# A change to a kernel

A Trainium2 kernel in raw Bass. Each change is traced through the code before it is run; then its result is given, and at the end why.

## The inputs

From the reference program:

~~~python
kernel_name = 'mk_decoder_preln_d2_seqx_r4_7da46f'
~~~

The reference program's inputs, by name, type and shape:

~~~text
x: float32 [2, 1024, 256]
ctx_1024: float32 [2, 154, 256]
mask_BxSxS2_bk1: bool [2, 1024, 154]
L0_attn_Wq: float32 [256, 512]
L0_attn_Wk: float32 [256, 1024]
L0_attn_Wv: float32 [256, 512]
L0_attn_Wb: float32 [256, 8]
L0_attn_Wa: float32 [256, 4]
L0_attn_Wg: float32 [256, 256]
L0_attn_Wo: float32 [256, 256]
L0_attn_A_log: float32 [4]
L0_attn_dt_bias: float32 [4]
L0_attn_wq_conv: float32 [512, 4]
L0_attn_wk_conv: float32 [1024, 4]
L0_attn_wv_conv: float32 [512, 4]
L0_attn_o_norm_weight: float32 [64]
L0_xattn_Wq: float32 [1024, 256]
L0_xattn_bq: float32 [1024]
L0_xattn_Wkv: float32 [2048, 256]
L0_xattn_bkv: float32 [2048]
L0_xattn_Wo: float32 [256, 1024]
L0_xattn_bo: float32 [256]
L0_ffn_Wg: float32 [256, 8]
L0_ffn_W1: float32 [8, 256, 1024]
L0_ffn_b1: float32 [8, 1024]
L0_ffn_W2: float32 [8, 1024, 256]
L0_ffn_b2: float32 [8, 256]
L1_attn_Wqkv: float32 [768, 256]
L1_attn_Wproj: float32 [256, 256]
L1_attn_bproj: float32 [256]
L1_xattn_Wq: float32 [256, 256]
L1_xattn_bq: float32 [256]
L1_xattn_Wk: float32 [256, 256]
L1_xattn_bk: float32 [256]
L1_xattn_Wv: float32 [256, 256]
L1_xattn_bv: float32 [256]
L1_xattn_Wo: float32 [256, 256]
L1_xattn_bo: float32 [256]
L1_ffn_gate_w: float32 [32, 256]
L1_ffn_gate_bias: float32 [32]
L1_ffn_expert_gate: float32 [32, 128, 256]
L1_ffn_expert_up: float32 [32, 128, 256]
L1_ffn_expert_down: float32 [32, 256, 128]
L1_ffn_shared_gate: float32 [256, 256]
L1_ffn_shared_up: float32 [256, 256]
L1_ffn_shared_down: float32 [256, 256]
~~~

## The kernel

This version passes the check below. Parts that the changes do not touch are left out, as marked.

~~~python
from contextlib import ExitStack
import numpy as np
import concourse.bass as bass
from concourse import mybir
F32 = mybir.dt.float32
F32R = mybir.dt.float32r
BF16 = mybir.dt.bfloat16
I32 = mybir.dt.int32
U8 = mybir.dt.uint8
ALU = mybir.AluOpType
ACT = mybir.ActivationFunctionType
AX = mybir.AxisListType.X
P = 128
B, T, D = 2, 1024, 256
NT = B * T // P
TB = T // P
# ... lines 17 to 22 left out
R = P // B
CT = R // NH
NC = T // CT
NB = 8
BT_ = T // NB
CB = BT_ // CT
NCH = (H * DK + NH * H * DK + NH * H * DV) // P
LEVELS = [1, 2, 4, 8, 16, 32]
XH, XD = 16, 64
NE0, FF, CAP = 8, 1024, 512
DIGIT = 3
AH, AD, WIN = 16, 16, 128
NE1, TOPK, NG, TOPG, FI, RSCALE = 32, 8, 4, 2, 128, 2.5
NSH = 2
NB4, EB = 8, 4
SMALL, BIG = 2 * P, 4 * P
NBIG, NSMALL = 11, 9
RW = 292
def constant_arrays():
# ... lines 42 to 68 left out
    at, n = {}, 0
    for k, a in c.items():
        at[k] = (n, a.shape[1])
# ... lines 72 to 80 left out
    ids = np.stack([np.repeat(P * np.arange(NT)[None], P, 0), np.repeat(p[:, None], NT, 1)], 2)
# ... lines 82 to 84 left out
    def __init__(self, sem, n=0):
        self.sem, self.n, self.at = sem, n, {}
    def mark(self, *step):
        self.n += 1
        self.at[step] = self.n
class Bank:
    def __init__(self, ap, filled, emptied):
        self.ap, self.filled, self.emptied, self.n, self.at = ap, filled, emptied, 0, {}
    def turn(self, *step):
        self.n += 1
        self.at[step] = self.n
class Engine:
    def __init__(self, e, own):
        self.e, self.own, self.n, self.known = e, own, 0, {}
    def wait_ge(self, sem, value):
        if value > self.known.get(id(sem), 0):
            self.e.wait_ge(sem, value)
            self.known[id(sem)] = value
    def step(self, instruction):
        self.n += 1
        instruction.then_inc(self.own, 1)
    def settle(self):
        self.wait_ge(self.own, self.n)
def bc(ap, n):
    return ap.unsqueeze(len(ap.shape)).broadcast_to(list(ap.shape) + [n])
def program(nc, a, out, stages="ABCDEF"):
    _, at, _, _ = constant_arrays()
    with ExitStack() as ctx:
        def sem(name):
            return ctx.enter_context(nc.semaphore(name))
        counts = {}
        def count(name):
            before = counts.get(name)
            counts[name] = Count(before.sem, before.n) if before else Count(sem(name))
# ... lines 119 to 121 left out
        banks = [Bank(ctx.enter_context(nc.psum_tensor(f"bank{i}", [P, 512], F32))[:, :],
                      sem(f"bank{i}_filled"), sem(f"bank{i}_emptied")) for i in range(8)]
        own = {k: sem(f"{k}_steps") for k in ("pe", "dve", "act", "pool", "sp")}
        X = sb("X", [P, NT, D])
# ... lines 126 to 132 left out
        xn = sb("xn", [P, 2, 2, D])
        wa = sb("wa", [P, 8192])
        XT = sb("XT", [P, KD, B * T])
# ... lines 136 to 138 left out
        const = lambda k: wide[:, at[k][0]:at[k][0] + at[k][1]]
        ident, ones = const("ident"), const("ones")
# ... lines 141 to 151 left out
        weights_in = {k: sem(f"weights_{k}_in") for k in stages if k != "F"}
        rows = wa[:, 4 * 3 * D:4 * 3 * D + NT * RW].rearrange("p (n d) -> p n d", n=NT)
        token_rows = nc.dram_tensor("token_rows", [B * T, RW], F32).ap()
        token_list = nc.dram_tensor("token_list", [NB4 * B * T + BIG], mybir.dt.uint32).ap()
        gate_in, rows_cleared = sem("f_gate_in"), sem("f_rows_cleared")
# ... lines 157 to 162 stand in the diff
            def load_x(i):
                tiles = slice(i * NT // 4, (i + 1) * NT // 4)
                y.e.dma_start(X[:, tiles, :], a["x"].rearrange("b (t p) d -> p (b t) d", p=P)[:, tiles, :]).then_inc(x_in[i], 16)
# ... lines 166 to 172 left out
        def weight_view(name, w, lo, part=P):
            k, n = a[name].shape[0] // part, a[name].shape[1]
            return w[0:part, lo:lo + k * n].rearrange("p (k n) -> p k n", k=k), lo + k * n
        def by_rows(name, part=P):
# ... lines 177 to 180 left out
        def fence(e, k):
# ... lines 182 to 185 left out
            else:
                for done, value in x_done[stages[stages.index(k) - 1]]:
                    e.wait_ge(done, value)
# ... lines 189 to 199 left out
        def plan_ln(s, bank=None):
# ... lines 201 to 211 left out
        def ln_filled(e, k, n2):
            e.wait_ge(ln_home[k, n2].filled, ln_home[k, n2].at["ln", k, n2])
        def ln_emptied(e, k, n2):
            e.wait_ge(ln_home[k, n2].emptied, ln_home[k, n2].at["ln", k, n2])
# ... lines 216 to 221 left out
        def ln_dve(v, s):
            what, k, n2 = s
            tiles = (2 * n2, 2 * n2 + 1)
# ... lines 225 to 250 left out
        def ln_pe(t, s):
# ... lines 252 to 255 left out
            t.wait_ge(b.emptied, b.at["ln", k, n2] - 1)
# ... lines 257 to 267 left out
        class Route:
            def __init__(self):
                self.spare = 0
                self.gw, self.gb = self.part(KD, NE1), self.part(NE1)
                self.sc, self.ch, self.mk, self.sel = (self.part(NTH, NE1) for _ in range(4))
                self.most, self.next, self.much = (self.part(NTH, NG) for _ in range(3))
# ... lines 274 to 290 stand in the diff
                self.spare += n
                assert self.spare <= 4 * KD * D + P + WD_MORE, self.spare
                letters = "abcd"[:len(shape)]
                return wd[:, first:first + n].rearrange(f"p ({' '.join(letters)}) -> p {' '.join(letters)}",
                                                        **dict(zip(letters, shape)))
            def bank(self, s, bank):
# ... lines 297 to 302 stand in the diff
        def plan_route(s, bank=None):
            what, h = s[0], s[1]
            if what in ("logits", "rank"):
                ro.bank(s, bank)
            elif s == ("choose", h, 2):
                counted_in.mark(h)
            elif s == ("choose", h, 3):
                row_ready.mark(h)
            elif what == "place":
                value_made.mark(h)
# ... lines 313 to 353 stand in the diff
            e.wait_ge(ro.at[s].emptied, ro.at[s].at[("R",) + s])
        def route_pe(t, s):
            what, h = s[0], s[1]
            b = ro.at[s]
# ... lines 358 to 403 stand in the diff
                v.step(v.e.reduce_sum(line(much), by8(mk), AX))
                v.step(v.e.scalar_tensor_tensor(sel, mk, NEG, ch, ALU.mult, ALU.add)); v.settle()
            elif what == "top":
                v.step(v.e.tensor_reduce(line(next_), by8(sel), AX, ALU.max))
                v.step(v.e.tensor_scalar(much, much, 2.0, NEG, ALU.is_lt, ALU.mult)); v.settle()
                v.step(v.e.tensor_tensor(much, much, most, ALU.add)); v.settle()
# ... lines 410 to 448 stand in the diff
                v.step(v.e.tensor_scalar(one, one, RSCALE, None, ALU.mult)); v.settle()
                v.e.tensor_tensor(rows[:, tiles, D:D + NE1], mk, bc(one, NE1), ALU.mult).then_inc(row_ready.sem, 1)
# ... lines 451 to 477 stand in the diff
        wr_in = [sem(f"f_expert_in{i}") for i in range(4)]
        wr = [wa[:, i * 3 * D:(i + 1) * 3 * D] for i in range(4)]
# ... lines 480 to 487 left out
        def high_act(c, s):
            i = s[1]
            if s[0] == "high":
                for n2 in (2 * i, 2 * i + 1):
                    ln_emptied(c, "F", n2)
                c.e.activation(xh[i][:, :, :], XT[:, :, i * 4 * P:(i + 1) * 4 * P], ACT.Copy).then_inc(parts_of["x_high"].sem, 1)
# ... lines 494 to 496 left out
        def low_dve(v, s):
            i = s[1]
            high, low = (parts_of[n] for n in (("x_high", "x_low") if s[0] == "high" else ("high_done", "split_done")))
            v.wait_ge(high.sem, high.at[i,])
            if s[0] == "high":
                v.e.tensor_tensor(xl[i][:, :, :], XT[:, :, i * 4 * P:(i + 1) * 4 * P], whole(xh[i][:, :, :]), ALU.subtract).then_inc(low.sem, 1)
            else:
                w = wp[i % len(wp)]
                v.e.tensor_tensor(w[:, 1], wr[i % 4], whole(w[:, 0]), ALU.subtract).then_inc(low.sem, 1)
        def stage_a(sx):
            t_ = lambda name, shape, dt=F32: sb("a_" + name, shape, dt, ctx=sx)
# ... lines 508 to 512 left out
            def place(home, *shape):
# ... lines 514 to 524 left out
            nbt, G, eKd = t_("nbt", U4), t_("G", U4), t_("eKd", U4)
            GCe = t_("GCe", [P, NC, B, H])
            line = lambda x: x[:].rearrange("p c h -> p (c h)")
# ... lines 528 to 566 left out
            tiles = list(range(H, 3 * H)) + list(range(H)) + list(range(3 * H, NCH))
# ... lines 568 to 581 left out
            c_ = {n: Count(sem("a_" + n)) for n in names}
            (gate_dve, gate_act, history, conv_done, silu_done, squared, root_in, root_exp, coef_ready, shifted, decayed, e_ready, grown_ready, q_squared, x_start, ud_ready, sd_ready, o_var, o_exp, o_root, weighed, gated) = (c_[n] for n in names)
            rows_out, wba_in = sem("a_rows_out"), sem("a_wba_in")
# ... lines 585 to 607 left out
            for t in range(-2, NC + 4):
                C, A_, B_ = t, t + 1, t + 2
# ... lines 610 to 644 left out
                chain = 0 <= C < NC
                late, early = 0 <= A_ < NC, B_ < NC
# ... lines 647 to 732 left out
            last = ("proj", NB - 1, tiles[-1])
# ... lines 734 to 741 left out
            flat = lambda x: x.rearrange("p h d -> p (h d)")
# ... lines 743 to 969 left out
            def vector(v):
                par = const("par")
                for s in order:
# ... lines 973 to 978 left out
                    if what == "conv":
                        _, n, c = s
                        A_ = acc_of(n, c)
# ... lines 982 to 1234 left out
            def gpsimd(g_):
# ... lines 1236 to 1239 left out
                for s in order:
# ... lines 1241 to 1269 left out
                    elif what == "small":
                        n = s[1]
                        cs = slice(n * CB, (n + 1) * CB)
                        C = cn[:, n % 2]
# ... lines 1274 to 1289 left out
                        g_.e.tensor_tensor(e_, e_, const("after").unsqueeze(1).broadcast_to([P, CB * H, R]),
                                           ALU.add).then_inc(shifted.sem, 1)
# ... lines 1292 to 1679 left out
                        g.wait_ge(xn_ready.sem, xn_ready.at["B", n2])
# ... lines 1681 to 1683 left out
        def stage_c(sx):
# ... lines 1685 to 1703 left out
            CUT, MID = 3 * NT // 4, CAP // 2
# ... lines 1705 to 1920 left out
            def vector(v):
                fence(v, "C")
                for s in order:
# ... lines 1924 to 1931 left out
                        v.step(v.e.tensor_scalar(later[:, :], const("tri"), -1.0, None, ALU.add)); v.settle()
# ... lines 1933 to 1940 left out
                    elif what == "digit":
# ... lines 1942 to 1947 left out
                        for half in range(2):
                            tiles = slice(CUT, NT) if half else slice(0, CUT)
# ... lines 1950 to 2057 left out
            def gpsimd(g):
                fence(g, "C")
                g.e.iota(iota[:, :], [[1, CAP]], base=-MID, channel_multiplier=0,
                         allow_small_or_imprecise_dtypes=True).then_inc(iota_ready, 1)
# ... lines 2062 to 2113 left out
        def stage_d(sx):
            t_ = lambda name, shape, dt=F32: sb("d_" + name, shape, dt, ctx=sx)
            NQ4, NPB = AH // 4, 8
            G = 2 * NT
# ... lines 2118 to 2129 left out
            AO = [t_(f"AO{i}", [P, AH, AD]) for i in range(2)]
# ... lines 2131 to 2201 left out
            tiles = lambda n: (1,) if n % TB == 0 else (0, 1)
# ... lines 2203 to 2208 left out
            def tensor(t):
                for s in order:
# ... lines 2211 to 2285 left out
                    elif what == "flip":
                        n = s[1]
                        emptied(t, "across", 2 * n + 1)
                        flat = AO[n % 2][:].rearrange("p h d -> p (h d)")
# ... lines 2290 to 2370 left out
            def scalar(c):
                fence(c, "D")
                for s in order:
# ... lines 2374 to 2392 left out
                    elif what == "keys" and s[2] == 0:
# ... lines 2394 to 2398 left out
                        c.e.activation(QT[:, :, n % 3, :], b.ap.rearrange("p (m c) -> p m c", m=NQ4), ACT.Copy,
                                       scale=AD ** -0.5).then_inc(b.emptied, 1)
# ... lines 2401 to 2433 left out
            def gpsimd(g):
# ... lines 2435 to 2439 left out
                for s in order:
# ... lines 2441 to 2451 left out
                    elif what == "bias":
                        n2 = s[1]
                        g.wait_ge(bo_in, 16)
                        g.wait_ge(xn_ready.sem, xn_ready.at["D", n2])
                        both = X[:, 2 * n2:2 * n2 + 2, :]
                        g.e.tensor_tensor(both, both, bo[:, :].unsqueeze(1).broadcast_to([P, 2, D]), ALU.add).then_inc(biased.sem, 1)
            return tensor, vector, scalar, gpsimd, sync
        def stage_e(sx):
            t_ = lambda name, shape, dt=F32: sb("e_" + name, shape, dt, ctx=sx)
            MT, NPB = AH * 32 // P, 8
            G = 2 * NT
# ... lines 2463 to 2467 left out
                ahead[n] for n in ("bq", "bk", "bv", "bo", "mask8", "shut", "in", "shut_ready"))
            KT = t_("KT", [P, MT, B * S2])
            V = t_("V", [HALF, B, 2, AH, 32])
# ... lines 2471 to 2478 stand in the diff
            AO = [t_(f"AO{i}", [P, AH, AD]) for i in range(2)]
            AOT = [t_(f"AOT{i}", [P, KD, P]) for i in range(2)]
# ... lines 2481 to 2484 left out
            cleared, bq_scaled = sem("e_cleared"), sem("e_bq_scaled")
            biased, max_ready, weighted = (count(n) for n in ("biased", "max_ready", "weighted"))
            sc = AD ** -0.5
# ... lines 2488 to 2494 stand in the diff
                turn = [("turn", g - 1, h) for h in range(2)] if 0 <= g - 1 < G else []
# ... lines 2496 to 2503 stand in the diff
                elif g // 8 + 1 < NT // 4:
                    order += [("query", g // 8 + 1, g % 8 // 2)]
                if g % 4 == 3 and g > 4:
# ... lines 2507 to 2522 stand in the diff
            for s in order:
                k = ("E",) + s
                what = s[0]
# ... lines 2526 to 2578 left out
            def sync(y):
                y.e.dma_start(mask8[:, :, :], a["mask"].rearrange("(n p) s -> p n s", p=P)).then_inc(w_in, 16)
# ... lines 2581 to 2587 left out
                y.e.dma_start(ro.gw, by_rows("f_gate")).then_inc(gate_in, 16)
                y.e.dma_start(ro.gb, on_all("f_gb")).then_inc(gate_in, 16)
            def tensor(t):
                t.wait_ge(w_in, 144)
                for s in order:
# ... lines 2593 to 2676 left out
                    elif what == "flip":
                        n = s[1]
                        emptied(t, "across", 2 * n + 1)
                        flat = AO[n % 2][:].rearrange("p h d -> p (h d)")
# ... lines 2681 to 2749 left out
            def scalar(c):
                fence(c, "E")
                c.wait_ge(w_in, 144)
                for s in order:
# ... lines 2754 to 2768 left out
                    elif what == "query":
# ... lines 2770 to 2775 left out
                        c.e.activation(Q[n4 % 2][:, m, :], b.ap, ACT.Identity, bias=bq[:, m:m + 1],
                                       scale=sc).then_inc(b.emptied, 1)
# ... lines 2778 to 2808 left out
            def gpsimd(g):
# ... lines 2810 to 2814 left out
                for s in order:
                    if s[0] == "stat":
# ... lines 2817 to 2822 stand in the diff
            return tensor, vector, scalar, gpsimd, sync
        def stage_f(sx):
            t_ = lambda name, shape, dt=F32: sb("f_" + name, shape, dt, ctx=sx)
            NR, NWP, NH_, LAG = 4, 5, 3, 2
            last = NT // 2 - 1
# ... lines 2828 to 2831 left out
            gate = [t_(f"G{i}", [P, 4 * P]) for i in range(2)]
            ex = [t_(f"ex{i}", [P, BIG // P, RW]) for i in range(2)]
            exT = [t_(f"exT{i}", [P, 2, KD, BIG], F32R) for i in range(2)]
            Y = [t_(f"Y{i}", [P, BIG // P, D]) for i in range(2)]
            wsel = [t_(f"wsel{i}", [P, BIG // P, EB]) for i in range(2)]
# ... lines 2837 to 2844 stand in the diff
            onehot, table = t_("onehot", [P, NDYN, NB4]), t_("table", [P, NDYN, 2], I32)
            rest, full, cum, used, taken = (t_(n, [P, NB4]) for n in ("rest", "full", "cum", "used", "taken"))
            steps, blk = t_("steps", [P, 2, NB4]), t_("blk", [P, NB4])
# ... lines 2848 to 2858 left out
            slots = [BIG if i is not None and i < NBIG else SMALL for i in entry]
            tiles_before = [sum(slots[:t]) // P for t in range(NTILE + 1)]
            NSP = 4 * NSH
            NP, NW = NSP + EB * NTILE, NSH + EB * NTILE
            arrived_by = [sum(slots[i] for i in range(t % 2, t + 1, 2)) // P for t in range(NTILE)]
            tile_of = lambda p: divmod(p - NSP, EB)
            weight_of = lambda p: p % NSH if p < NSP else p - NSP + NSH
            first_pass = lambda k: k if k < NSH else k - NSH + NSP
# ... lines 2867 to 2878 stand in the diff
                if p == NSP:
                    for h in range(2):
                        order += [("down", p - LAG + h, half) for half in range(2)] + [("turn", 0, h)] * (h < slots[0] // SMALL)
# ... lines 2882 to 2904 left out
            for s in order:
# ... lines 2906 to 2921 left out
                elif what == "down" and s[1] < NSP and s[1] % NSH:
                    before = ("down", s[1] - 1, s[2])
# ... lines 2924 to 2938 left out
            x_done["F"] = [(out_begun, 64), (scattered, 16 * tiles_before[NTILE])]
            filled = lambda e, *s: e.wait_ge(at[s].filled, at[s].at[("F",) + s])
            emptied = lambda e, *s: e.wait_ge(at[s].emptied, at[s].at[("F",) + s])
            free = lambda e, *s: e.wait_ge(at[s].emptied, at[s].at[("F",) + s] - 1)
            pair = lambda p: (banks[p % 2 * 2], banks[p % 2 * 2 + 1])
            done = lambda e, b, *s: e.wait_ge(b.filled, b.at[("F",) + s])
# ... lines 2945 to 2954 left out
            def sync(y):
                place = {}
# ... lines 2957 to 2967 left out
                def load_list(t):
# ... lines 2969 to 2971 left out
                    place[t] = (y.e.value_load(table[0:1, entry[t], 0:1], min_val=0, max_val=NB4 * B * T),
                                y.e.value_load(table[0:1, entry[t], 1:2], min_val=0, max_val=NE1 - EB))
                    if t >= NB4 + 3:
                        rows_arrived(y, t - 3)
                    y.e.dma_start(pick[t % 3][:, 0:n], token_list[bass.ds(place[t][0], slots[t])].rearrange("(p s) -> p s", s=n)
# ... lines 2977 to 2993 stand in the diff
                    if k == 8:
                        for n4 in range(4):
                            downs_emptied(y, 2 * n4 + 1)
                            tiles = slice(4 * n4, 4 * n4 + 4)
                            y.e.dma_start(out.rearrange("b (t p) d -> p (b t) d", p=P)[:, tiles, :],
                                          X[:, tiles, :]).then_inc(out_begun, 16)
# ... lines 3000 to 3006 left out
            def tensor(t):
                for s in order:
# ... lines 3009 to 3028 left out
                    elif what == "up":
# ... lines 3030 to 3032 left out
                        if p < NSP:
                            t.wait_ge(x_low.sem, x_low.at[p // NSH,])
                            high, low = xh[p // NSH], xl[p // NSH]
                        else:
# ... lines 3037 to 3039 left out
                            high, low = exT[tile % 2][:, 0, :, 0:n], exT[tile % 2][:, 1, :, 0:n]
                        for b, lo in zip(pair(p), (0, D)):
                            t.wait_ge(b.emptied, b.at["F", "up", p] - 1)
# ... lines 3043 to 3046 left out
                    elif what == "down":
                        _, p, half = s
                        w, h = wp[weight_of(p) % NWP], hp[p % NH_]
                        t.wait_ge(pair(p)[1].emptied, pair(p)[1].at["F", "up", p])
# ... lines 3051 to 3103 left out
            def vector(v):
                fence(v, "F")
                for s in order:
# ... lines 3107 to 3156 left out
                    elif what == "part":
# ... lines 3158 to 3161 left out
                        v.e.tensor_tensor(hp[q][:, 1, 0:n], up.ap[:, 0:n], whole(hp[q][:, 0, 0:n]), ALU.subtract).then_inc(up.emptied, 1)
# ... lines 3163 to 3183 left out
            def scalar(c):
                fence(c, "F")
                for s in order:
# ... lines 3187 to 3195 left out
                    elif what == "prep":
# ... lines 3197 to 3201 left out
                        c.e.activation(ido[t % 4][:, 0:n], ex[t % 2][:, 0:n, D + NE1], ACT.Copy).then_inc(ids_ready.sem, 1)
# ... lines 3203 to 3236 left out
            def gpsimd(g):
                fence(g, "F")
                iota = lambda x, pattern, first: g.e.iota(x, pattern, base=first, channel_multiplier=0,
                                                          allow_small_or_imprecise_dtypes=True)
# ... lines 3241 to 3243 left out
                iota(steps[:, 1, :], [[SMALL, NB4]], 0)
                iota(blk[:, :], [[1, NB4]], 0).then_inc(counts_made, 1)
                g.e.iota(ro.spare_list, [[1, P]], base=0, channel_multiplier=P).then_inc(spare_made, 1)
                for s in order:
                    what = s[0]
                    if what == "stat":
# ... lines 3250 to 3256 stand in the diff
                        else:
                            g.wait_ge(pick_in[t % 3], 16 * ((t - NB4) // 3 + 1))
                            which_rows = pick[t % 3][:, m:m + 1]
                        if t > 1:
                            filled(g, "turn", t - 2, slots[t - 2] // SMALL - 1)
                            g.wait_ge(prepared.sem, prepared.at[t - 2,])
                            g.wait_ge(ids_ready.sem, ids_ready.at[t - 2,])
                        g.e.indirect_dma_start(ex[t % 2][:, m, :], None, token_rows, bass.IndirectOffsetOnAxis(which_rows, 0),
                                               bounds_check=B * T - 1).then_inc(ex_in[t % 2], 16)
# ... lines 3266 to 3314 left out
        def _(e):
# ... lines 3316 to 3319 left out
            for done, value in x_done[stages[-1]]:
                y.wait_ge(done, value)
def lay_out(i):
    f = np.ascontiguousarray
    wide, _, masks, small = constant_arrays()
# ... lines 3325 to 3373 left out
~~~

## The check

Each version is built for the chip and then run in the instruction-level simulator with its race detector on. The run must end, and the outputs must be finite and agree with the reference within bounds. A version can fail by a data race, a semaphore race, a deadlock, NaN or inf, wrong values, a read of memory that it has not written, or a refusal by the build. The simulator fills memory that was never written with NaN and refuses most reads of bytes that still belong to an earlier tile.

## Change 1, to the kernel above

~~~diff
--- before.py
+++ after.py
@@ -157,6 +157,7 @@
         rows_out, list_out = sem("f_rows_out"), sem("f_list_out")
         inverse_ready = sem("f_inverse_ready")
         row_ready, counted_in = (count(n) for n in ("row_ready", "counted_in"))
+        ramp_made = sem("f_ramp_made")
         slot_made, value_made, hot_made, hot_used = (count(n) for n in ("slot_made", "value_made", "hot_made", "hot_used"))
         hot = {}
         def load_constants(y):
@@ -274,17 +275,22 @@
                 self.c1, self.c2 = (self.mk.rearrange("p n e -> p (n e)")[:, q * NTH * NG * NG:(q + 1) * NTH * NG * NG]
                                     .rearrange("p (n a b) -> p n a b", n=NTH, a=NG) for q in range(2))
                 self.top8, self.one, self.total = self.part(NTH, 8), self.part(NTH), self.part(NB4)
-                self.member, self.upto, self.before = self.part(2, NB4, NTH), self.part(2, NB4, NTH), self.part(NB4, NTH)
+                self.member, self.upto = ([self.part(NB4, size_of(h)) for h in range(3)] for _ in range(2))
+                self.before = self.part(NB4 * NTH)
                 self.late, self.base, self.spot = self.part(NT), self.part(NB4), self.part(NTH, NB4)
-                self.new_tile, self.new_block = self.part(NTH, NE1), self.part(NB4, NTH)
-                self.low, self.high = self.part(NTH, NB4), self.part(NTH, NB4)
-                self.ramp, self.steps = self.part(P // 2).bitcast(F16), self.part(NT)
+                self.new_tile = self.part(NTH, NE1)
+                self.new_block = [self.part(NB4, size_of(h)) for h in range(2)]
+                self.slot, self.part_of = self.part(NTH, NB4), self.part(NTH, NB4)
+                self.low, self.high = (self.part(NTH * NB4 // 2).bitcast(F16).rearrange("p (n b) -> p n b", b=NB4) for _ in range(2))
+                self.steps = self.part(NT * NB4 // 2).bitcast(F16).rearrange("p (a b) -> p a b", b=NB4)
+                self.ids = self.part(NT // 2).bitcast(F16)
+                self.ramp = xn[:, :, :, :].rearrange("p i m c -> p (i m c)").bitcast(F16)[:, 0:P * NB4].rearrange("p (c b) -> p c b", b=NB4)
                 self.inverse = self.part(P).bitcast(mybir.dt.uint32)
                 self.turned = self.part(P).bitcast(mybir.dt.uint32)
                 spare = wa[:, 4 * 3 * D + NT * RW:]
                 self.first, self.whole, self.spare_list = spare[:, 0:P], spare[:, P:2 * P], spare[0:BIG // P, 2 * P:3 * P].bitcast(mybir.dt.uint32)
                 self.value = ctxT[:, :, :].rearrange("p k n -> p (k n)")[:, 0:NTH * NB4 * NT // 2].bitcast(F16)
-                self.value = self.value.rearrange("p (n b a) -> p n b a", n=NTH, b=NB4)
+                self.value = self.value.rearrange("p (n a b) -> p n a b", n=NTH, b=NB4)
                 self.at = {}
             def part(self, *shape):
                 n, first = int(np.prod(shape)), self.spare
@@ -297,6 +303,8 @@
                 self.at[s] = bank
                 bank.turn("R", *s)
         NTH, F16, WD_MORE, WHOLE = NT // 2, mybir.dt.float16, 448, 1.5 * 2.0 ** 23
+        borders = [0, NT // 2, 3 * NT // 4, NT]
+        first_of, size_of, tiles_of = (lambda h: borders[h]), (lambda h: borders[h + 1] - borders[h]), (lambda h: slice(*borders[h:h + 2]))
         def route_steps(h):
             return [("logits", h), ("top", h, 0), ("top", h, 1), ("group", h), ("choose", h, 0), ("choose", h, 1), ("choose", h, 2),
                     ("choose", h, 3), ("rank", h)]
@@ -313,41 +321,45 @@
             elif what == "hot":
                 hot_made.mark(h, s[2])
             elif what == "inverse":
-                if s[2] == 0:
-                    ro.bank(("inverse", h), bank)
-                if s[2] < NTH - 1:
+                if s[1:] in ((0, 0), (2, 0)):
+                    ro.bank(("inverse", h // 2), bank)
+                if s[2] < size_of(h) - 1 or h == 0:
                     hot_used.mark(h, s[2])
             if what == "rank":
                 slot_made.mark(h)
         def hot_lanes(h, n):
-            return hot[h][n % len(hot[h])]
+            return hot[h][(n + (0 if h == 2 else first_of(h))) % len(hot[h])]
         def route_hot(e, s):
             what, h = s[0], s[1]
             e.wait_ge(slot_made.sem, slot_made.at[h,])
             if what == "place":
-                if h:
-                    route_filled(e, "inverse", h - 1)
-                ids = rows[:, h * NTH:(h + 1) * NTH, D + NE1]
-                e.step(e.e.tensor_tensor(ro.value, bc(ro.high, NT), ro.steps.unsqueeze(1).unsqueeze(1).broadcast_to([P, NTH, NB4, NT]),
-                                         ALU.is_equal)); e.settle()
-                e.e.tensor_tensor(ro.value, ro.value, bc(bc(ids, NB4), NT), ALU.mult).then_inc(value_made.sem, 1)
+                n = size_of(h)
+                value = ro.value[:, 0:n]
+                high = ro.high[:, 0:n].unsqueeze(2).broadcast_to([P, n, NT, NB4])
+                e.step(e.e.tensor_tensor(value, high, ro.steps.unsqueeze(1).broadcast_to([P, n, NT, NB4]), ALU.is_equal)); e.settle()
+                e.e.tensor_tensor(value, value, bc(bc(ro.ids[:, tiles_of(h)], NT), NB4), ALU.mult).then_inc(value_made.sem, 1)
             else:
                 n = s[2]
-                if n >= len(hot[h]):
-                    e.wait_ge(hot_used.sem, hot_used.at[h, n - len(hot[h])])
-                e.e.tensor_tensor(hot_lanes(h, n), bc(ro.low[:, n, :], P), ro.ramp.unsqueeze(1).broadcast_to([P, NB4, P]),
+                if h < 2:
+                    e.wait_ge(ramp_made, 1)
+                    i = first_of(h) + n - len(hot[h])
+                    if i >= 0:
+                        e.wait_ge(hot_used.sem, hot_used.at[int(i >= NTH), i % NTH])
+                e.e.tensor_tensor(hot_lanes(h, n), ro.low[:, n].unsqueeze(1).broadcast_to([P, P, NB4]), ro.ramp,
                                   ALU.is_equal).then_inc(hot_made.sem, 1)
         def inverse_pe(t, s):
             _, h, n = s
-            b = ro.at["inverse", h]
+            b = ro.at["inverse", h // 2]
             if n == 0:
-                t.wait_ge(b.emptied, b.at["R", "inverse", h] - 1)
+                if h != 1:
+                    t.wait_ge(b.emptied, b.at["R", "inverse", h // 2] - 1)
                 t.wait_ge(value_made.sem, value_made.at[h,])
             t.wait_ge(hot_made.sem, hot_made.at[h, n])
+            last = h > 0 and n == size_of(h) - 1
             for k in range(NB4):
-                i = t.e.matmul(b.ap[:, k * NT:(k + 1) * NT], hot_lanes(h, n)[:, k, :], ro.value[:, n, k, :],
-                               start=n == 0 and k == 0, stop=n == NTH - 1, skip_group_check=True)
-            i.then_inc(b.filled if n == NTH - 1 else hot_used.sem, 1)
+                i = t.e.matmul(b.ap[:, k * NT:(k + 1) * NT], hot_lanes(h, n)[:, :, k], ro.value[:, n, :, k],
+                               start=n == 0 and k == 0 and h != 1, stop=last, skip_group_check=True)
+            i.then_inc(b.filled if last else hot_used.sem, 1)
         def route_filled(e, *s):
             e.wait_ge(ro.at[s].filled, ro.at[s].at[("R",) + s])
         def route_emptied(e, *s):
@@ -358,46 +370,55 @@
             t.wait_ge(b.emptied, b.at[("R",) + s] - 1)
             if what == "logits":
                 t.wait_ge(gate_in, 32)
-                for n2 in range(4 * h, 4 * h + 4):
+                for n2 in range(first_of(h) // 2, first_of(h + 1) // 2):
                     ln_emptied(t, "F", n2)
-                for m in range(NTH):
+                for m in range(size_of(h)):
+                    n = first_of(h) + m
                     for j in range(KD):
-                        i = t.e.matmul(b.ap[:, m * NE1:(m + 1) * NE1], XT[:, j, (NTH * h + m) * P:(NTH * h + m + 1) * P], ro.gw[:, j, :],
+                        i = t.e.matmul(b.ap[:, m * NE1:(m + 1) * NE1], XT[:, j, n * P:(n + 1) * P], ro.gw[:, j, :],
                                        start=j == 0, stop=j == KD - 1, skip_group_check=True)
             else:
                 t.wait_ge(counted_in.sem, counted_in.at[h,])
+                n = size_of(h)
                 flat = lambda x: x.rearrange("p b n -> p (b n)")
-                all_ = b.ap[:, 0:NTH * NB4]
-                t.e.matmul(all_, const("tri"), flat(ro.member[:, h]), start=True, stop=False, skip_group_check=True)
-                i = t.e.matmul(all_, ones, flat(ro.before), start=False, stop=h == 0, skip_group_check=True)
-                if h:
-                    first = ro.upto[:, 0, :, NTH - 1]
-                    t.e.matmul(all_.rearrange("p (b n) -> p b n", b=NB4), ones, bc(first, NTH),
-                               start=False, stop=True, skip_group_check=True)
+                all_ = b.ap[:, 0:n * NB4]
+                t.e.matmul(all_, const("tri"), flat(ro.member[h]), start=True, stop=False, skip_group_check=True)
+                i = t.e.matmul(all_, ones, ro.before[:, 0:n * NB4], start=False, stop=h == 0, skip_group_check=True)
+                totals = [ro.upto[k][:, :, size_of(k) - 1] for k in range(h + 1)]
+                for k in range(h):
+                    i = t.e.matmul(all_.rearrange("p (b n) -> p b n", b=NB4), ones, bc(totals[k], n),
+                                   start=False, stop=k == h - 1, skip_group_check=True)
+                if h == 2:
                     counts_ = b.ap[:, NTH * NB4:(NTH + 1) * NB4]
-                    t.e.matmul(counts_, ones, first, start=True, stop=False, skip_group_check=True)
-                    i = t.e.matmul(counts_, ones, ro.upto[:, 1, :, NTH - 1], start=False, stop=True, skip_group_check=True)
+                    for k in range(3):
+                        i = t.e.matmul(counts_, ones, totals[k], start=k == 0, stop=k == 2, skip_group_check=True)
             i.then_inc(b.filled, 1)
         def route_act(a_, s):
             h, b = s[1], ro.at[s]
             if h:
                 a_.wait_ge(row_ready.sem, row_ready.at[h - 1,])
             route_filled(a_, *s)
-            a_.e.activation(ro.sc, b.ap[:, 0:NTH * NE1].rearrange("p (n e) -> p n e", n=NTH), ACT.Exp, scale=-1.0).then_inc(b.emptied, 1)
+            n = size_of(h)
+            a_.e.activation(ro.sc[:, 0:n], b.ap[:, 0:n * NE1].rearrange("p (n e) -> p n e", n=n), ACT.Exp, scale=-1.0).then_inc(b.emptied, 1)
         def route_dve(v, s):
             what, h = s[0], s[1]
             flat = lambda x: x.rearrange("p n g m -> p n (g m)")
             line = lambda x: x.rearrange("p n g -> p (n g)")
-            sc, ch, mk, sel, most, next_, much, one, c1, c2 = ro.sc, ro.ch, ro.mk, ro.sel, ro.most, ro.next, ro.much, ro.one, ro.c1, ro.c2
+            N = size_of(h)
+            sc, ch, mk, sel, most, next_, much, one, c1, c2, spot = (
+                x[:, 0:N] for x in (ro.sc, ro.ch, ro.mk, ro.sel, ro.most, ro.next, ro.much, ro.one, ro.c1, ro.c2, ro.spot))
+            top8, new_tile, before = ro.top8[:, 0:N], ro.new_tile[:, 0:N], ro.before[:, 0:N * NB4]
+            slot, part_of, low, high = (x[:, 0:N] for x in (ro.slot, ro.part_of, ro.low, ro.high))
+            member, upto = ro.member[h], ro.upto[h]
             by_tile = lambda x: x.rearrange("p b n -> p n b")
             by8 = lambda x: x.rearrange("p n (g m) -> p (n g) m", g=NG)
-            tiles = slice(h * NTH, (h + 1) * NTH)
+            tiles = tiles_of(h)
             if what == "logits":
                 route_emptied(v, *s)
                 v.wait_ge(gate_in, 32)
                 v.step(v.e.tensor_scalar(sc, sc, 1.0, None, ALU.add)); v.settle()
                 v.step(v.e.reciprocal(sc, sc)); v.settle()
-                v.step(v.e.tensor_tensor(ch, sc, ro.gb.unsqueeze(1).broadcast_to([P, NTH, NE1]), ALU.add)); v.settle()
+                v.step(v.e.tensor_tensor(ch, sc, ro.gb.unsqueeze(1).broadcast_to([P, N, NE1]), ALU.add)); v.settle()
             elif s == ("top", h, 0):
                 v.step(v.e.tensor_reduce(line(most), by8(ch), AX, ALU.max)); v.settle()
                 v.step(v.e.tensor_tensor(by8(mk), by8(ch), bc(line(most), NE1 // NG), ALU.is_equal)); v.settle()
@@ -410,39 +431,39 @@
                 v.step(v.e.tensor_tensor(next_, next_, much, ALU.max)); v.settle()
                 v.step(v.e.tensor_tensor(most, most, next_, ALU.add)); v.settle()
             elif what == "group":
-                me, other = most.unsqueeze(3).broadcast_to([P, NTH, NG, NG]), most.unsqueeze(2).broadcast_to([P, NTH, NG, NG])
+                me, other = most.unsqueeze(3).broadcast_to([P, N, NG, NG]), most.unsqueeze(2).broadcast_to([P, N, NG, NG])
                 v.step(v.e.tensor_tensor(c1, other, me, ALU.is_equal))
                 v.step(v.e.tensor_tensor(c2, other, me, ALU.is_gt)); v.settle()
-                v.step(v.e.tensor_tensor(flat(c1), flat(c1), const("earlier").unsqueeze(1).broadcast_to([P, NTH, NG * NG]), ALU.mult)); v.settle()
+                v.step(v.e.tensor_tensor(flat(c1), flat(c1), const("earlier").unsqueeze(1).broadcast_to([P, N, NG * NG]), ALU.mult)); v.settle()
                 v.step(v.e.tensor_tensor(c1, c1, c2, ALU.add)); v.settle()
                 v.step(v.e.reduce_sum(most, c1, AX)); v.settle()
                 v.step(v.e.tensor_scalar(most, most, float(TOPG), None, ALU.is_lt)); v.settle()
                 v.step(v.e.tensor_tensor(by8(ch), by8(ch), bc(line(most), NE1 // NG), ALU.mult)); v.settle()
             elif s == ("choose", h, 0):
-                for m in range(NTH):
-                    v.step(v.e.max(ro.top8[:, m, :], ch[:, m, :]))
+                for m in range(N):
+                    v.step(v.e.max(top8[:, m, :], ch[:, m, :]))
                 v.settle()
             elif s == ("choose", h, 1):
-                th = bc(ro.top8[:, :, TOPK - 1], NE1)
+                th = bc(top8[:, :, TOPK - 1], NE1)
                 v.step(v.e.tensor_tensor(mk, ch, th, ALU.is_gt)); v.settle()
                 v.step(v.e.reduce_sum(one, mk, AX))
                 v.step(v.e.tensor_tensor(ch, ch, th, ALU.is_equal)); v.settle()
                 v.step(v.e.tensor_scalar(one, one, -1.0, float(TOPK), ALU.mult, ALU.add))
-                v.step(v.e.tensor_tensor_scan(line(sel), line(ro.new_tile), line(ch), 0.0, ALU.mult, ALU.add)); v.settle()
+                v.step(v.e.tensor_tensor_scan(line(sel), line(new_tile), line(ch), 0.0, ALU.mult, ALU.add)); v.settle()
             elif s == ("choose", h, 2):
                 v.step(v.e.tensor_tensor(sel, sel, bc(one, NE1), ALU.is_le)); v.settle()
                 v.step(v.e.tensor_tensor(sel, sel, ch, ALU.mult)); v.settle()
                 v.step(v.e.tensor_tensor(sel, sel, mk, ALU.add)); v.settle()
-                v.step(v.e.tensor_reduce(by_tile(ro.member[:, h]), sel.rearrange("p n (b j) -> p n b j", b=NB4), AX, ALU.max)); v.settle()
-                v.step(v.e.tensor_tensor_scan(line(ro.upto[:, h]), line(ro.new_block), line(ro.member[:, h]), 0.0, ALU.mult, ALU.add)); v.settle()
+                v.step(v.e.tensor_reduce(by_tile(member), sel.rearrange("p n (b j) -> p n b j", b=NB4), AX, ALU.max)); v.settle()
+                v.step(v.e.tensor_tensor_scan(line(upto), line(ro.new_block[int(h > 0)]), line(member), 0.0, ALU.mult, ALU.add)); v.settle()
                 if h:
                     route_emptied(v, "rank", h - 1)
-                v.e.tensor_tensor(ro.before, ro.upto[:, h], ro.member[:, h], ALU.subtract).then_inc(counted_in.sem, 1)
+                v.e.tensor_tensor(before, line(upto), line(member), ALU.subtract).then_inc(counted_in.sem, 1)
             elif what == "choose":
                 late = bc(ro.late[:, tiles], NB4)
-                v.step(v.e.scalar_tensor_tensor(ro.spot, by_tile(ro.member[:, h]), 0.0, late, ALU.is_equal, ALU.mult))
+                v.step(v.e.scalar_tensor_tensor(spot, by_tile(member), 0.0, late, ALU.is_equal, ALU.mult))
                 v.step(v.e.tensor_tensor(mk, sel, sc, ALU.mult)); v.settle()
-                v.step(v.e.tensor_tensor(ro.spot, ro.spot, ro.base.unsqueeze(1).broadcast_to([P, NTH, NB4]), ALU.add))
+                v.step(v.e.tensor_tensor(spot, spot, ro.base.unsqueeze(1).broadcast_to([P, N, NB4]), ALU.add))
                 v.step(v.e.reduce_sum(one, mk, AX)); v.settle()
                 v.step(v.e.tensor_scalar(one, one, 1e-20, None, ALU.add)); v.settle()
                 v.step(v.e.reciprocal(one, one)); v.settle()
@@ -451,27 +472,31 @@
             else:
                 b = ro.at[s]
                 route_filled(v, *s)
-                if h:
-                    route_filled(v, "inverse", h - 1)
+                if h == 1:
+                    v.wait_ge(hot_used.sem, hot_used.at[0, NTH - 1])
+                elif h == 2:
+                    route_filled(v, "inverse", 0)
                     v.step(v.e.tensor_copy(ro.total, b.ap[:, NTH * NB4:(NTH + 1) * NB4]))
-                v.e.tensor_tensor(ro.low, b.ap[:, 0:NTH * NB4].rearrange("p (b n) -> p n b", b=NB4), ro.spot,
+                v.e.tensor_tensor(slot, b.ap[:, 0:N * NB4].rearrange("p (b n) -> p n b", b=NB4), spot,
                                   ALU.add).then_inc(b.emptied, 1)
                 route_emptied(v, *s)
-                v.step(v.e.tensor_scalar(ro.high, ro.low, 1.0 / P, -(P - 1) / (2.0 * P), ALU.mult, ALU.add)); v.settle()
-                v.step(v.e.tensor_scalar(ro.high, ro.high, WHOLE, None, ALU.add)); v.settle()
-                v.step(v.e.tensor_scalar(ro.high, ro.high, -WHOLE, None, ALU.add)); v.settle()
-                v.e.scalar_tensor_tensor(ro.low, ro.high, -float(P), ro.low, ALU.mult, ALU.add).then_inc(slot_made.sem, 1)
+                v.step(v.e.tensor_scalar(part_of, slot, 1.0 / P, -(P - 1) / (2.0 * P), ALU.mult, ALU.add)); v.settle()
+                v.step(v.e.tensor_scalar(part_of, part_of, WHOLE, None, ALU.add)); v.settle()
+                v.step(v.e.tensor_scalar(part_of, part_of, -WHOLE, None, ALU.add)); v.settle()
+                v.step(v.e.tensor_copy(high, part_of))
+                v.e.scalar_tensor_tensor(low, part_of, -float(P), slot, ALU.mult, ALU.add).then_inc(slot_made.sem, 1)
+                v.settle()
         def route_start_dve(v):
             ids = small[:, 3 * P:3 * P + 2 * NT].rearrange("p (n c) -> p n c", c=2)
             v.wait_ge(const_in, 48)
             v.step(v.e.tensor_scalar(ro.late, ids[:, :, 0], -1.0, float(B * T), ALU.mult, ALU.add)); v.settle()
             v.step(v.e.tensor_tensor(ro.late, ro.late, ids[:, :, 1], ALU.subtract)); v.settle()
-            v.step(v.e.tensor_scalar(rows[:, :, D + NE1], ro.late, -1.0, float(B * T), ALU.mult, ALU.add)); v.settle()
+            v.step(v.e.tensor_scalar(rows[:, :, D + NE1], ro.late, -1.0, float(B * T), ALU.mult, ALU.add))
+            v.step(v.e.tensor_scalar(ro.ids, ro.late, -1.0, float(B * T), ALU.mult, ALU.add)); v.settle()
         def route_start_pool(g):
             g.e.iota(ro.base, [[0, NB4]], base=-1, channel_multiplier=0, allow_small_or_imprecise_dtypes=True)
-            g.e.iota(ro.ramp, [[1, P]], base=0, channel_multiplier=0, allow_small_or_imprecise_dtypes=True)
-            g.e.iota(ro.steps, [[1, NT]], base=0, channel_multiplier=0, allow_small_or_imprecise_dtypes=True)
-            for mask in (ro.new_tile, ro.new_block):
+            g.e.iota(ro.steps, [[1, NT], [0, NB4]], base=0, channel_multiplier=0, allow_small_or_imprecise_dtypes=True)
+            for mask in [ro.new_tile] + ro.new_block:
                 g.e.memset(mask[:, :, 1:], 1.0)
                 g.e.memset(mask[:, :, 0:1], 0.0)
             g.e.memset(rows[:, :, D + NE1 + 1:], 0.0).then_inc(rows_cleared, 1)
@@ -2471,8 +2496,8 @@
             OT = [t_(f"OT{i}", [P, 2, P]) for i in range(2)]
             Q = [t_(f"Q{i}", [P, MT, 4 * P]) for i in range(2)]
             lanes = [Q[0][:, :, :].rearrange("p m c -> p (m c)"), xn[:, :, :, :].rearrange("p i m c -> p (i m c)")]
-            hot[0] = [x.bitcast(F16)[:, i * NB4 * P:(i + 1) * NB4 * P].rearrange("p (b c) -> p b c", b=NB4)
-                      for x, n in zip(lanes, (4, 2)) for i in range(n)]
+            hot[0] = hot[1] = [x.bitcast(F16)[:, i * NB4 * P:(i + 1) * NB4 * P].rearrange("p (c b) -> p c b", b=NB4)
+                               for x, places in zip(lanes, (range(4), (1,))) for i in places]
             Pm = [t_(f"P{i}", [P, 2, S2]) for i in range(NPB)]
             PT = [t_(f"PT{i}", [HALF, 2, 2, 2, P]) for i in range(NPB // 2)]
             mx, rec = t_("mx", [P, NPB, 2]), t_("rec", [P, 8])
@@ -2488,7 +2513,7 @@
             order = [("key", m) for m in range(MT)] + [("query", 0, m) for m in range(MT)]
             order += [("norm", "E", NT // 2 - 1), ("value", 0, 0), ("value", 0, 1), ("ln", "E", NT // 2 - 1)]
             order += [("value", 1, 0), ("value", 1, 1)]
-            first_half = route_steps(0)
+            chains = [(21, route_steps(0)), (29, route_steps(1))]
             first_parts = {14: [("high", 0)], 16: [("split", 0)], 18: [("split", 1)], 27: [("high", 1)], 31: [("high", 2)]}
             for g in range(G + 3):
                 m, n = g // 2, g // 2 - 2
@@ -2496,8 +2521,8 @@
                 scores, exps = ([(what, g, r) for r in range(4)] if g < G else [] for what in ("score", "exp"))
                 order += turn[0:1] + [("mix", g - 2)] * (0 <= g - 2 < G)
                 order += scores + exps[0:1] + [("flip", n)] * (g % 2 == 0 and 0 <= n < NT) + turn[1:2] + exps[1:4]
-                if 0 <= g - 21 < (len(first_half) + 1) // 2:
-                    order += first_half[2 * (g - 21):2 * (g - 21) + 1]
+                for g0, chain in chains:
+                    order += chain[2 * (g - g0):2 * (g - g0) + 1] if g >= g0 else []
                 order += [("across", g - 2)] * (0 <= g - 2 < G)
                 if g % 2 == 0:
                     order += [("out", n)] * (0 <= n < NT) + [("stat", "F", n // 2)] * (0 <= n < NT - 1 and n % 2)
@@ -2507,16 +2532,19 @@
                     order += [("norm", "F", (g - 7) // 4)]
                 if g % 4 == 0 and 0 <= g // 4 - 2 < NT // 2 - 1:
                     order += [("ln", "F", g // 4 - 2)]
-                if 0 <= g - 21 < (len(first_half) + 1) // 2:
-                    order += first_half[2 * (g - 21) + 1:2 * (g - 20)]
+                for g0, chain in chains:
+                    order += chain[2 * (g - g0) + 1:2 * (g - g0) + 2] if g >= g0 else []
                 if g % 4 == 0 and g < G:
                     order += [("bias", g // 4)]
                 order += first_parts.get(g, [])
-                order += [("place", 0)] * (g == G - 3)
-                if G - 2 <= g < G + 2:
-                    order += [("hot", 0, 2 * (g - G + 2) + i) for i in range(2)]
-                if g >= G:
-                    order += [("inverse", 0, i) for i in range(3 * (g - G), min(3 * (g - G + 1), NTH))]
+                if g == 26:
+                    order += [("place", 0)]
+                if 26 <= g < 31:
+                    order += [("hot", 0, g - 26)]
+                if g == G:
+                    order += [("inverse", 0, n) for n in range(5)] + [("hot", 0, n) for n in range(5, NTH)]
+                    order += [("inverse", 0, n) for n in range(5, NTH)]
+            order += [("place", 1)] + [(what, 1, n) for n in range(size_of(1)) for what in ("hot", "inverse")]
             order += [("keep", 0)]
             assert all(("out", n) in order for n in range(NT))
             at, turns = {}, 0
@@ -2817,6 +2845,10 @@
                         ln_pool(g, s)
                     elif s[0] == "bias":
                         n2 = s[1]
+                        if n2 == NT // 4:
+                            filled(g, "value", 1, 1)
+                            g.e.iota(ro.ramp, [[1, P], [0, NB4]], base=0, channel_multiplier=0,
+                                     allow_small_or_imprecise_dtypes=True).then_inc(ramp_made, 1)
                         g.wait_ge(xn_ready.sem, xn_ready.at["E", n2])
                         both = X[:, 2 * n2:2 * n2 + 2, :]
                         g.e.tensor_tensor(both, both, bo[:, :].unsqueeze(1).broadcast_to([P, 2, D]), ALU.add).then_inc(biased.sem, 1)
@@ -2837,8 +2869,8 @@
             spread = t_("spread", [P, BIG // P, NB4, EB])
             ido = [t_(f"id{i}", [P, BIG // P], mybir.dt.uint32) for i in range(4)]
             pick = [t_(f"pick{i}", [P, BIG // P], mybir.dt.uint32) for i in range(3)]
-            hot[1] = [y[:, :, :].rearrange("p m c -> p (m c)").bitcast(F16)[:, i * NB4 * P:(i + 1) * NB4 * P]
-                      .rearrange("p (b c) -> p b c", b=NB4) for y in Y for i in range(2)]
+            hot[2] = [y[:, :, :].rearrange("p m c -> p (m c)").bitcast(F16)[:, i * NB4 * P:(i + 1) * NB4 * P]
+                      .rearrange("p (c b) -> p c b", b=NB4) for y in Y for i in range(2)]
             out_rows = out.rearrange("b t d -> (b t) d")
             NDYN = NBIG + NSMALL
             seq, which, start = t_("seq", [P, NDYN]), t_("which", [P, NDYN]), t_("start", [P, NDYN])
@@ -2867,12 +2899,11 @@
             last_pass = lambda k: NSP - NSH + k if k < NSH else k - NSH + NSP
             size = lambda p: 4 * P if p < NSP else slots[tile_of(p)[0]]
             halves = lambda p: size(p) // (2 * P)
-            second = route_steps(1)
-            hots = [(what, 1, n) for n in range(NTH) for what in ("hot", "inverse")]
-            at_pass = {2: [("ln", "F", last)], 3: second[0:8], 5: second[8:] + [("place", 1)] + hots + [("keep", 1), ("list",)]}
-            at_pass[5] += [("gather", t, j) for t in range(2) for j in range(slots[t] // P)]
-            at_pass[6] = [("high", 3)]
-            at_pass.update({NSP + 1 + i: [("table", i)] for i in range(4)})
+            final = route_steps(2)
+            hots = [(what, 2, n) for n in range(size_of(2)) for what in ("hot", "inverse")]
+            at_pass = {1: [("ln", "F", last)], 2: final[0:8], 4: final[8:] + [("place", 2)] + hots + [("keep", 1), ("list",)]}
+            at_pass[4] += [("gather", t, j) for t in range(2) for j in range(slots[t] // P)]
+            at_pass[5] = [("high", 3)]
             order = [("stat", "F", last)] + [("norm", "F", last)]
             for p in range(NP + LAG + 6):
                 order += at_pass.get(p, [])
@@ -2977,17 +3008,18 @@
                                   ).then_inc(pick_in[t % 3], 16)
                 def store_rows(h):
                     y.wait_ge(row_ready.sem, row_ready.at[h,])
-                    y.e.dma_start(token_rows[h * NTH * P:(h + 1) * NTH * P].rearrange("(n p) r -> p n r", p=P),
-                                  rows[:, h * NTH:(h + 1) * NTH, :]).then_inc(rows_out, 16)
+                    y.e.dma_start(token_rows[first_of(h) * P:first_of(h + 1) * P].rearrange("(n p) r -> p n r", p=P),
+                                  rows[:, tiles_of(h), :]).then_inc(rows_out, 16)
                 for k in range(NR):
                     fetch(k)
                 store_rows(0)
+                store_rows(1)
                 fence(y, "F")
                 y.wait_ge(spare_made, 1)
                 y.e.dma_start(token_list[NB4 * B * T:].rearrange("(p s) -> p s", s=P), ro.spare_list).then_inc(list_out, 16)
                 for k in range(NR, NR + 2):
                     fetch(k)
-                store_rows(1)
+                store_rows(2)
                 emptied(y, "list")
                 y.e.dma_start(token_list[0:NB4 * B * T].rearrange("(p s) -> p s", s=P), ro.turned).then_inc(list_out, 16)
                 for k in range(NR + 2, NW):
@@ -3250,7 +3282,7 @@
                         ln_pool(g, s)
                     elif what == "gather":
                         _, t, m = s
-                        g.wait_ge(rows_out, 32)
+                        g.wait_ge(rows_out, 48)
                         if t < NB4:
                             g.wait_ge(inverse_ready, 1)
                             which_rows = ro.inverse[:, t * NT + m:t * NT + m + 1]
~~~

### Trace

1. The hunks, in the order of the diff.
   - 157: new semaphore `ramp_made`.
   - 274: `Route` is laid out again. `member`/`upto`/`new_block` become lists, `low`/`high`/`steps`/`ids` are fp16, `ramp` moves onto `xn`, `value` is ordered (n a b).
   - 297: `borders`, `first_of`, `size_of`, `tiles_of`, for three parts.
   - 313: `plan_route` and the hot, place and inverse code. One inverse bank turn now serves parts 0 and 1.
   - 358 to 451: PE, ACT and DVE routing by part; `slot`, `part_of`, `ids`; the pool start.
   - 2471 to 2507: `hot[0] = hot[1]` with five lanes, and the stage E order with two chains.
   - 2817: the ramp iota in stage E's gpsimd.
   - 2837: `hot[2]` on `Y`.
   - 2867: stage F's `at_pass` is rewritten, and the `("table", i)` entry is removed.
   - 2977, 3250: three row stores, and `rows_out` 48.

2. Space in `Route`, in fp32 words. gw 64 and gb 32 make 96. Four score arrays of 256 give 1120. Three of 32 give 1216. top8 64, one 8 and total 8 give 1296. member and upto at 128 each give 1552. before 64, late 16, base 8 and spot 64 give 1704. new_tile 256 and new_block 96 give 2056. slot and part_of give 2184. low and high at 32 each give 2248. steps 64, ids 8, inverse 128 and turned 128 give 2576. The assert allows 4·KD·D + P + WD_MORE, with KD = 2: 2048 + 128 + 448 = 2624. It fits.

3. Does the ramp on `xn` collide? `P * NB4` = 1024 fp16 is 2048 bytes, half of `xn` (4096 bytes). The lane list keeps `(1,)`, the other half. The iota comes at bias 4 (g = 16), after `filled(g, "value", 1, 1)`. That PE work follows `("ln", "E", NT // 2 - 1)` in the order, and the Trainium skill's TensorE page says matmuls complete in program order, so stage E's transposes out of `xn` are over. Stage F's normalised rows have a place of their own, columns 0:D of `rows`. The printed lines do not show whether "norm F" also touches `xn`; that stays a small doubt.

4. Who orders the hot lanes? Q[0] gives lanes 0 to 3 and `xn` lane 4. `hot(0,0)` is at g = 26 and waits on `slot_made` of part 0. That follows rank 0 (g = 25), itself behind the scores of g = 23, the last to use query block 2 in Q[0]. For `hot(0,5)`, i = 5 − 5 = 0, so it waits for `hot_used` of inverse (0,0), which precedes it in the order. Part 1, n = 0 gives i = 3; n = 3 gives i = 6, and `hot_used.at[0, 6]` exists because part 0 marks all eight. PE increments `hot_used` for all of part 0, as `last` needs `h > 0`. Parts 1 and 2 end with `filled` at n = 3, unmarked. Counts and marks agree.

5. Rewrites of `low`, `high` and `value`. Rank 1 waits `hot_used.at[0, NTH - 1]`, so PE has read all of part 0. Rank 2 waits for the filled inverse turn 0, which ends with part 1. `place` follows `slot_made`, so the rewrite of `value` is behind the same waits. `high` is copied just before the `low` op that increments `slot_made`; the engine is FIFO, and `v.settle()` after it serves a DVE reader.

6. Inverse PSUM flags. Only part 0 and part 2 at n = 0, k = 0 set start, which clears the bank; the other column groups find clear bits and overwrite, one of the two idioms in the Trainium skill's PSUM page. Part 1 accumulates onto part 0. Could rank 1 at g = 33 sit in the bank held since g = 32? The bank choice in stage E is left out, so this stays open.

7. Values. fp16 must hold ids up to 2047, low up to 127 and high up to 15, all exact. Logits of part 1 need n2 = 4 and 5; "ln F 5" is at g = 28 and the chain starts at g = 29. Rank 2 adds totals of parts 0 and 1, and counts all three. `rows_out` gets three stores of 16, so 48 agrees.

8. Stage F's `at_pass`. Before: pass 2 ln, 3 and 5 routing, 6 high, and `at_pass.update({NSP + 1 + i: [("table", i)] for i in range(4)})`. After: passes 1, 2, 4 and 5 only. The first three moved one pass earlier; are the table steps anywhere in the new text? `final`, `hots`, keep, list, gather and `high` are all the new lists contain. NSP = 8, so passes 9 to 12 used to emit table 0 to 3 and now `at_pass.get(p, [])` gives nothing. The left-out order lines are unchanged; for them to emit these steps, the passing version would have emitted them twice.

9. What needs them? `load_list(t)` on sync does `y.e.value_load(table[0:1, entry[t], 0:1], ...)` and the same for column 1. `table` is a stage F tile with NDYN = 20 entries, computed from counts such as `ro.total`, which arrive only at run time. With no table step the engine program that walks `order` never reaches the instructions that write it. The wait ahead of the load falls in lines left out. One-shot events here use plain semaphores (`spare_made`, `counts_made`, `inverse_ready`), so a wait for the table's completion would find no increment, and sync would stop there. The `pick` loads behind it never go out; `g.wait_ge(pick_in[t % 3], ...)` for t ≥ NB4 then holds gpsimd, and the gathers, expert passes and output scatters behind it. If the mark is instead looked up by step, the build would stop on the missing key. If nothing waits, the load reads unwritten bytes.

10. Forecast. The routing split holds at the counts traced. The missing table steps are certain on every schedule; the likeliest form is a wait that nothing satisfies. A build stop or a read of unwritten `table` comes next, and the shared inverse bank in stage E could only add another deadlock.

Verdict before the run: it deadlocks (chance of passing: 13 in 100).

### Result

The version deadlocked.

~~~text
DeadlockException: Deadlock detected!
simulate(): machine quiescent with 8 timeline(s) still parked — deadlock:
  Core 0: SP is stuck at I-37798 (TensorLoad, kernel.py:3003): f_table_ready (Sem240) is 0 and must be >= 1. Nothing found on this core adds to it.
  Core 0: PL is stuck at I-36966 (EventSemaphore, just before kernel.py:3296): f_pick_in2 (Sem245) is 0 and must be >= 16. SP I-37817 (DMACopy, kernel.py:3007) would add 16, but comes 7 instructions after I-37798, where SP is stuck; 6 more instructions would add to it.
  Core 0: DVE is stuck at I-27639 (TensorTensor, kernel.py:530): high_done (Sem222) is 60 and must be >= 61. ACT I-34039 (Activation, kernel.py:521) would add 1, but ACT is stuck at it; 85 more instructions would add to it.
  Core 0: PE is stuck at I-19075 (EventSemaphore, just before kernel.py:3037): split_done (Sem223) is 44 and must be >= 45. DVE I-27639 (TensorTensor, kernel.py:530) would add 1, but DVE is stuck at it; 85 more instructions would add to it.
  Core 0: ACT is stuck at I-34039 (Activation, kernel.py:521): f_expert_in0 (Sem158) is 112 and must be >= 128. SP I-37819 (DMACopy, kernel.py:2998) would add 16, but comes 8 instructions after I-37798, where SP is stuck; 21 more instructions would add to it.
~~~

## Trying a fix

Steps 8 and 9 found this: with the `("table", i)` entries gone, nothing adds to `f_table_ready`, so SP stops at I-37798 and holds back the loads that raise `f_pick_in2` and `f_expert_in0`. The four entries must return; passes 9 to 12 remain free.

~~~diff
--- before.py
+++ after.py
@@ -2905,4 +2905,5 @@
             at_pass[4] += [("gather", t, j) for t in range(2) for j in range(slots[t] // P)]
             at_pass[5] = [("high", 3)]
+            at_pass.update({NSP + 1 + i: [("table", i)] for i in range(4)})
             order = [("stat", "F", last)] + [("norm", "F", last)]
             for p in range(NP + LAG + 6):
~~~

The restored entries put the table steps back into `order` at the passes of the passing version, now further behind the rank that writes `ro.total`, so the table load finds its increment. No tile or semaphore is added, and keys 9 to 12 collide with no other `at_pass` key. A second fault could still sit in the later expert passes or in wrong routing values, which the stopped run never compared; that is the remaining risk. Chance of passing: 88 in 100.

The patched version passed the check.

The pass confirms that the missing steps were the only thing stopping this check; the patched version was not run on a chip. The patch cures the fault: the table is filled again, not merely waited for. It adds no other ordering and takes back nothing of the change but the removal of that line. No run tested another hunk alone, so the `ramp` on `xn` and the shared inverse bank are not proven separately.

## Why change 1 failed

The deciding rule, from the message and the code, is that a wait needs an increment made by some emitted instruction. Before the change, the `at_pass.update` line put the instructions behind that increment into `order`. A chip would hang too: the Trainium skill's hang page lists unsatisfiable semaphore waits as a cause. Chip not run.

The trace in hindsight. The forecast was right, and for the real cause: steps 8 and 9 decided it. One sentence of step 8 is false, without effect on its conclusion: the new lists also contain `("ln", "F", last)` and `("place", 2)`, though neither is a table step.

Step 9 guessed at the wait, since it and the increment lie in left-out lines; the message confirms a wait that nothing satisfies, which rules out its other two forms, the missing key and the unwritten read.

Step 3's doubt about "norm F" and `xn`, and step 6's about the inverse bank in stage E, stand equally in the patched version, whose only difference is the restored line, so neither fails this check. Neither is settled for a chip.

To carry over. When a change rewrites a schedule table that drives several engines, list every step the old table emitted and find each in the new one; for a missing step, look for a load or wait that still depends on its result.
